# Double-buffering the split Q/K parts by head pair, with merged stacking DMAs and per-buffer completion semaphores

A Trainium2 kernel in raw Bass, reviewed for correctness before it was run.

## The reference

~~~python
import numpy as np
import jax
import jax.numpy as jnp
def _softmax(x, axis=-1):
    return jax.nn.softmax(x, axis=axis)
def _gelu(x):
    return jax.nn.gelu(x, approximate=True)
def _silu(x):
    return jax.nn.silu(x)
def _sigmoid(x):
    return jax.nn.sigmoid(x)
def _layernorm(x, axis=-1, eps=1e-05):
    m = jnp.mean(x, axis=axis, keepdims=True)
    v = jnp.var(x, axis=axis, keepdims=True)
    return (x - m) / jnp.sqrt(v + eps)
def _scatter_add(tgt, idx, src, axis=0):
    return tgt.at[idx].add(src)
def _segment_sum(src, seg, n):
    return jax.ops.segment_sum(src, seg, n)
kernel_name = 'mk_seq_postln_d1_jaxref_r8_bbc902'
def setup_inputs(seed: int=0):
    np.random.seed(seed)
    _w = jnp.asarray
    def _L0_attn_setup():
        import jax, jax.numpy as jnp
        import numpy as np
        B, N, D = (4, 256, 128)
        H, HD = (16, 64)
        MAX_SEQ = 512
        INNER = H * HD
        def _rope_tables(n, head_dim):
            inv_freq = 1.0 / 10000.0 ** (jnp.arange(0, head_dim, 2, dtype=jnp.float32) / head_dim)
            pos = jnp.arange(n, dtype=jnp.float32)
            ang = pos[:, None] * inv_freq[None, :]
            return (jnp.sin(ang), jnp.cos(ang))
        key = jax.random.key(seed)
        ks = jax.random.split(key, 5)
        s = 0.02
        return {'x': jax.random.normal(ks[0], (B, N, D), dtype=jnp.float32), 'ln_gamma': jnp.ones((D,), jnp.float32), 'ln_beta': jnp.zeros((D,), jnp.float32), 'w_qkv': jax.random.normal(ks[1], (D, 3 * INNER), dtype=jnp.float32) * s, 'w_out': jax.random.normal(ks[2], (INNER, D), dtype=jnp.float32) * s, 'b_out': jnp.zeros((D,), jnp.float32)}
    _L0_attn_in = _L0_attn_setup()
    def _L0_ffn_setup():
        import jax, jax.numpy as jnp
        import numpy as np
        TOPK = 4
        key = jax.random.key(seed)
        ks = jax.random.split(key, 9)
        B, T, D = (4, 256, 128)
        E, H = (32, 128)
        HS = H * TOPK
        s = lambda k, shape, fan: jax.random.normal(k, shape, dtype=jnp.float32) / np.sqrt(fan)
        return {'x': jax.random.normal(ks[0], (B, T, D), dtype=jnp.float32), 'router_w': s(ks[1], (E, D), D), 'router_bias': jnp.zeros((E,), dtype=jnp.float32), 'gate_w': s(ks[2], (E, H, D), D), 'up_w': s(ks[3], (E, H, D), D), 'down_w': s(ks[4], (E, D, H), H), 'sgate_w': s(ks[5], (HS, D), D), 'sup_w': s(ks[6], (HS, D), D), 'sdown_w': s(ks[7], (D, HS), HS)}
    _L0_ffn_in = _L0_ffn_setup()
    _d = {'L0_attn_x': _L0_attn_in['x'], 'L0_attn_ln_gamma': _L0_attn_in['ln_gamma'], 'L0_attn_ln_beta': _L0_attn_in['ln_beta'], 'L0_attn_w_qkv': _L0_attn_in['w_qkv'], 'L0_attn_w_out': _L0_attn_in['w_out'], 'L0_attn_b_out': _L0_attn_in['b_out'], 'L0_ffn_router_w': _L0_ffn_in['router_w'], 'L0_ffn_router_bias': _L0_ffn_in['router_bias'], 'L0_ffn_gate_w': _L0_ffn_in['gate_w'], 'L0_ffn_up_w': _L0_ffn_in['up_w'], 'L0_ffn_down_w': _L0_ffn_in['down_w'], 'L0_ffn_sgate_w': _L0_ffn_in['sgate_w'], 'L0_ffn_sup_w': _L0_ffn_in['sup_w'], 'L0_ffn_sdown_w': _L0_ffn_in['sdown_w']}
    _x0 = _d['L0_attn_x']
    _d['L0_attn_x'] = jax.random.normal(jax.random.fold_in(jax.random.key(seed), 1), (4, 512, 128), dtype=_x0.dtype)
    del _x0
    return _d
def reference(L0_attn_x, L0_attn_ln_gamma, L0_attn_ln_beta, L0_attn_w_qkv, L0_attn_w_out, L0_attn_b_out, L0_ffn_router_w, L0_ffn_router_bias, L0_ffn_gate_w, L0_ffn_up_w, L0_ffn_down_w, L0_ffn_sgate_w, L0_ffn_sup_w, L0_ffn_sdown_w):
    def _L0_attn_ref(x, ln_gamma, ln_beta, w_qkv, w_out, b_out):
        import jax, jax.numpy as jnp
        import numpy as np
        B, N, D = (4, 256, 128)
        H, HD = (16, 64)
        MAX_SEQ = 512
        INNER = H * HD
        def _rope_tables(n, head_dim):
            inv_freq = 1.0 / 10000.0 ** (jnp.arange(0, head_dim, 2, dtype=jnp.float32) / head_dim)
            pos = jnp.arange(n, dtype=jnp.float32)
            ang = pos[:, None] * inv_freq[None, :]
            return (jnp.sin(ang), jnp.cos(ang))
        b, n, d = x.shape
        mu = jnp.mean(x, axis=-1, keepdims=True)
        var = jnp.var(x, axis=-1, keepdims=True)
        xn = (x - mu) / jnp.sqrt(var + 1e-05) * ln_gamma + ln_beta
        qkv = xn @ w_qkv
        q, k, v = jnp.split(qkv, 3, axis=-1)
        def to_heads(t):
            return t.reshape(b, n, H, HD).transpose(0, 2, 1, 3)
        q, k, v = (to_heads(q), to_heads(k), to_heads(v))
        sin, cos = _rope_tables(n, HD)
        sin = sin[None, None]
        cos = cos[None, None]
        half = HD // 2
        def rotate(t):
            t1, t2 = (t[..., :half], t[..., half:])
            return jnp.concatenate([t1 * cos - t2 * sin, t2 * cos + t1 * sin], axis=-1)
        qr, kr = (rotate(q), rotate(k))
        scale = HD ** (-0.5)
        scores = jnp.einsum('bhid,bhjd->bhij', qr, kr) * scale
        probs = jax.nn.softmax(scores, axis=-1)
        out = jnp.einsum('bhij,bhjd->bhid', probs, v)
        out = out.transpose(0, 2, 1, 3).reshape(b, n, INNER)
        return out @ w_out + b_out
    def _L0_ffn_ref(x, router_w, router_bias, gate_w, up_w, down_w, sgate_w, sup_w, sdown_w):
        import jax, jax.numpy as jnp
        import numpy as np
        TOPK = 4
        B, T, D = x.shape
        flat = x.reshape(B * T, D)
        logits = flat.astype(jnp.float32) @ router_w.T + router_bias
        scores = jax.nn.softmax(logits, axis=-1)
        topk_scores, topk_idx = jax.lax.top_k(scores, TOPK)
        topk_scores = topk_scores / jnp.clip(topk_scores.sum(axis=-1, keepdims=True), 1e-12, None)
        h = jax.nn.silu(jnp.einsum('nd,ehd->neh', flat, gate_w)) * jnp.einsum('nd,ehd->neh', flat, up_w)
        expert_out = jnp.einsum('neh,edh->ned', h, down_w)
        sel = jnp.take_along_axis(expert_out, topk_idx[:, :, None], axis=1)
        out = (sel * topk_scores.astype(flat.dtype)[:, :, None]).sum(axis=1)
        out = out + jax.nn.silu(flat @ sgate_w.T) * (flat @ sup_w.T) @ sdown_w.T
        return out.reshape(B, T, D)
    x = L0_attn_x
    x = _layernorm(x + _L0_attn_ref(x, L0_attn_ln_gamma, L0_attn_ln_beta, L0_attn_w_qkv, L0_attn_w_out, L0_attn_b_out), axis=-1)
    x = _layernorm(x + _L0_ffn_ref(x, L0_ffn_router_w, L0_ffn_router_bias, L0_ffn_gate_w, L0_ffn_up_w, L0_ffn_down_w, L0_ffn_sgate_w, L0_ffn_sup_w, L0_ffn_sdown_w), axis=-1)
    return x
_drawn_inputs = setup_inputs
def setup_inputs(seed=0):
    import zlib
    import numpy as np
    out = dict(_drawn_inputs(seed))
    spreads = {'L0_attn_ln_gamma': (1.0, 0.2),
     'L0_attn_ln_beta': (0.0, 0.1),
     'L0_attn_b_out': (0.0, 0.1),
     'L0_ffn_router_bias': (0.0, 0.1)}
    factors = {}
    for name, (base, spread) in spreads.items():
        noise = np.random.default_rng([zlib.crc32(name.encode()), seed]).standard_normal(out[name].shape)
        drawn = base * np.exp(spread * noise) if base else spread * noise
        out[name] = jnp.asarray(drawn.astype(out[name].dtype))
    for name, factor in factors.items():
        out[name] = (out[name] * factor).astype(out[name].dtype)
    return out
~~~

## The kernel before

This version passed the check below.

Parts that the change does not touch are left out, as marked.

~~~python
from contextlib import ExitStack
import numpy as np
import concourse.bass as bass
from concourse import mybir
F32 = mybir.dt.float32
F32R = mybir.dt.float32r
ALU = mybir.AluOpType
ACT = mybir.ActivationFunctionType
AX_X = mybir.AxisListType.X
P = 128
BATCH, SEQ, D = 4, 512, 128
HEADS, HEAD_DIM = 16, 64
TILES = SEQ // P
PAIRS = HEADS // 2
HEAD_SLOTS = BATCH * HEADS
EXPERTS, HIDDEN, TOP_K = 32, 128, 4
SHARED = 4
BLOCKS = EXPERTS + SHARED
ITEMS = BLOCKS * BATCH
EPS = 1e-5
HALF = HEAD_DIM // 2
def positive(eng, sem, value):
# ... lines 23 to 35 left out
def layer_program(nc, x, gamma, beta, wqkv, wout, bout, rope, router_w, router_b, ffn_w, out):
    with ExitStack() as ctx:
        def sb(name, shape, dt=F32):
            return ctx.enter_context(nc.sbuf_tensor(name, shape, dt))
        def sem(name):
            return ctx.enter_context(nc.semaphore(name))
        psum = ctx.enter_context(nc.psum_tensor("psum", [P, 8, 512], F32))
        ident = sb("ident", [P, P])
        gamma_c = sb("gamma_c", [P, 1])
        beta_c = sb("beta_c", [P, 1])
        eps_c = sb("eps_c", [P, 1])
        ones_c = sb("ones_c", [P, 1])
        bout_row = sb("bout_row", [P, D])
        rbias_row = sb("rbias_row", [P, EXPERTS])
        router_sb = sb("router_sb", [D, EXPERTS])
        rope_sb = sb("rope_sb", [P, 2, 2, SEQ])
        x_tok = sb("x_tok", [P, BATCH * TILES, D])
        normed_tok = sb("normed_tok", [P, BATCH * TILES, D])
        stats = sb("stats", [P, BATCH * TILES, 6])
        mean_var = sb("mean_var", [P, BATCH * TILES, 2])
        std = sb("std", [P, BATCH * TILES, 1])
        xT = sb("xT", [P, BATCH, SEQ])
        xT_hi = sb("xT_hi", [P, BATCH, SEQ], F32R)
        xT_lo = sb("xT_lo", [P, BATCH, SEQ], F32R)
        wqkv_raw = sb("wqkv_raw", [P, 3, P])
        wqkv_hi = sb("wqkv_hi", [P, 3, P], F32R)
        wqkv_lo = sb("wqkv_lo", [P, 3, P], F32R)
        wout_sb = sb("wout_sb", [P, PAIRS, 2, D])
        qk_flat = sb("qk_flat", [P, 2, SEQ])
        qk_swap = sb("qk_swap", [P, 2, SEQ])
        qk_hi = sb("qk_hi", [P, 2, SEQ], F32R)
        qk_lo = sb("qk_lo", [P, 2, SEQ], F32R)
        stacks = sb("stacks", [P, 2, 2, 3, SEQ], F32R)
        v_flat = sb("v_flat", [P, SEQ])
        v_parts = sb("v_parts", [P, 4, 2, TILES, P], F32R)
        neg_max = sb("neg_max", [P, 4, TILES])
        row_sum = sb("row_sum", [P, 4, TILES])
        inv_sum = sb("inv_sum", [P, 4, TILES])
        probs = sb("probs", [P, 4, TILES, SEQ])
        probsT_hi = sb("probsT_hi", [P, TILES, SEQ], F32R)
        probsT_lo = sb("probsT_lo", [P, TILES, SEQ], F32R)
        headT = sb("headT", [P, 2, SEQ])
        logits = sb("logits", [P, 16, EXPERTS])
        row_stat = sb("row_stat", [P, 4, 16])
        SENT = EXPERTS + 4
        scores_r = sb("scores_r", [P, 16, SENT])
        marked = sb("marked", [P, 16, SENT])
        top8 = sb("top8", [P, 16, 8])
        weights_tok = probs[:, 0, :, :].rearrange("p t (a e) -> p (t a) e", e=P)
        weightsT = sb("weightsT", [P, BATCH, SEQ], F32R)
        ffn_raw = sb("ffn_raw", [P, 2, 3, P])
        ffn_hi = sb("ffn_hi", [P, 2, 3, P], F32R)
        ffn_lo = sb("ffn_lo", [P, 2, 3, P], F32R)
        pick = sb("pick", [P, BLOCKS])
        pick_wide = sb("pick_wide", [P, 2, P], F32R)
# ... lines 91 to 101 left out
        summed = sem("summed")
        stats_done = sem("stats_done")
        var_done = sem("var_done")
        std_done = sem("std_done")
        rstd_done = sem("rstd_done")
        normed = sem("normed")
        norm_turned = sem("norm_turned")
        xT_done = sem("xT_done")
        xT_hi_done = sem("xT_hi_done")
        xT_lo_done = sem("xT_lo_done")
        resid_done = sem("resid_done")
        out_done = sem("out_done")
        wqkv_in = sem("wqkv_in")
        wout_in = sem("wout_in")
        wq_staged = [sem(f"wqkv_staged{m}") for m in range(3)]
        wq_step = sem("wq_step")
        q_projected, k_projected, v_projected = sem("q_projected"), sem("k_projected"), sem("v_projected")
        q_flat_done, k_flat_done, v_flat_done = sem("q_flat_done"), sem("k_flat_done"), sem("v_flat_done")
        swapped = [sem("q_swapped"), sem("k_swapped")]
        rope_step = sem("rope_step")
        turned_by = [sem("q_turned_by"), sem("k_turned_by")]
        qk_hi_done = [sem("q_hi_done"), sem("k_hi_done")]
        rotated = [sem("q_rotated"), sem("k_rotated")]
        stacked = [sem("q_stacked"), sem("k_stacked")]
        v_turned = sem("v_turned")
        v_hi_done, v_lo_done = sem("v_hi_done"), sem("v_lo_done")
        scored = sem("scored")
        maxed = sem("maxed")
        exped = sem("exped")
        inverted = sem("inverted")
        probs_turned = sem("probs_turned")
        probsT_hi_done, probsT_lo_done = sem("probsT_hi_done"), sem("probsT_lo_done")
        mixed = sem("mixed")
        headT_done = sem("headT_done")
        head_projected = sem("head_projected")
        y_added = sem("y_added")
        r_logits = sem("r_logits")
        r_step = sem("r_step")
        r_exp = sem("r_exp")
        r_sent = sem("r_sent")
        weights_done = sem("weights_done")
        weights_turned = sem("weights_turned")
        weightsT_copied = sem("weightsT_copied")
        weightsT_done = sem("weightsT_done")
        pick_step = sem("pick_step")
        ffn_in = [sem("ffn_in0"), sem("ffn_in1")]
        ffn_step = sem("ffn_step")
# ... lines 149 to 158 left out
        CONSTS = 16 * 7
        block = ctx.enter_context(nc.Block())
        def tiles_of(b):
            return slice(TILES * b, TILES * (b + 1))
        @block.sync
        def _(sp):
            for b in range(BATCH):
                sp.dma_start(x_tok[:, tiles_of(b), :], x_dram[:, b, :, :]).then_inc(x_in[b], 16)
                if b == 0:
                    sp.dma_start(wqkv_raw[:], wqkv[:, 0, :, :]).then_inc(wqkv_in, 16)
                    sp.dma_start(wout_sb[:], wout).then_inc(wout_in, 16)
            sp.dma_start(gamma_c[:], gamma).then_inc(consts_in, 16)
            sp.dma_start(beta_c[:], beta).then_inc(consts_in, 16)
            sp.dma_start(rope_sb[:], rope).then_inc(consts_in, 16)
            sp.dma_start(bout_row[:], bout).then_inc(consts_in, 16)
            sp.dma_start(rbias_row[:], router_b).then_inc(consts_in, 16)
            sp.dma_start(router_sb[:], router_w).then_inc(consts_in, 16)
            sp.dma_start(ffn_raw[:], ffn_w[:, 0:2, :, :]).then_inc(consts_in, 16)
            def value(v):
                if not isinstance(v, int):
                    sp.compute_val(v)
                return v
            def wait_all(*waits):
                for s, v in [(s, value(v)) for s, v in waits]:
                    positive(sp, s, v)
            def swap(m, done, w):
                wait_all((done, w + 1), (rotated[m], w))
                for piece in range(4):
                    src = HALF * piece
                    dst = HALF * (piece ^ 1)
                    sp.dma_start(qk_swap[dst:dst + HALF, m, :], qk_flat[src:src + HALF, m, :])\
                        .then_inc(swapped[m], 16)
            def stack(m, w, buf):
                wait_all((rotated[m], w + 1), (scored, 8 * w - 8))
                for s in range(2):
                    rows = slice(HEAD_DIM * s, HEAD_DIM * (s + 1))
                    top, low = slice(0, HEAD_DIM), slice(HEAD_DIM, P)
                    moves = [(stacks[top, buf, s, m, :], qk_hi), (stacks[low, buf, s, m, :], qk_lo)]
                    if m == 1:
                        moves += [(stacks[top, buf, s, 2, :], qk_lo), (stacks[low, buf, s, 2, :], qk_hi)]
                    for dst, src in moves:
                        sp.dma_start(dst.bitcast(F32), src[rows, m, :].bitcast(F32)).then_inc(stacked[m], 16)
            def slot(h, r, live):
                if r % 2 == 1 and live(5):
                    swap(0, q_flat_done, 4 * h + (r + 5) // 2)
                if r % 2 == 0 and live(4):
                    swap(1, k_flat_done, 4 * h + (r + 4) // 2)
                if r % 2 == 0 and live(2):
                    w, buf = 4 * h + (r + 2) // 2, (r + 2) // 2 % 2
                    stack(0, w, buf)
                    stack(1, w, buf)
                if r == 0 and live(8):
                    nxt = value(h + 1)
                    for m in range(3):
                        sp.wait_ge(wq_staged[m], nxt)
                    sp.dma_start(wqkv_raw[:], wqkv[:, bass.ds(nxt, 1), :, :].rearrange("p a m n -> p (a m) n"))\
                        .then_inc(wqkv_in, 16)
            run_slots(sp, slot, HEAD_SLOTS, 5, 4)
            for par in range(2):
                sp.wait_ge(ffn_staged, par + 1)
                sp.dma_start(ffn_raw[:, par, :, :], ffn_w[:, 2 + par, :, :]).then_inc(ffn_in[par], 16)
            with sp.Fori(1, BLOCKS // 2 - 1) as h:
                for par in range(2):
                    block_no, count = value(2 * h + (2 + par)), value(2 * h + (par + 1))
                    sp.wait_ge(ffn_staged, count)
                    sp.dma_start(ffn_raw[:, par, :, :],
                                 ffn_w[:, bass.ds(block_no, 1), :, :].rearrange("p a m n -> p (a m) n"))\
                        .then_inc(ffn_in[par], 16)
            for b in range(BATCH):
                sp.wait_ge(normed, 2 * BATCH + b + 1)
                sp.dma_start(out_dram[:, b, :, :], normed_tok[:, tiles_of(b), :]).then_inc(out_done, 16)
            sp.wait_ge(out_done, 16 * BATCH)
        @block.tensor
        def _(pe):
            def three(dst, w_hi, w_lo, m_hi, m_lo, start=True, stop=True):
                nc.tensor.matmul(dst, w_lo, m_hi, start=start, stop=False)
                nc.tensor.matmul(dst, w_hi, m_lo, start=False, stop=False)
                return nc.tensor.matmul(dst, w_hi, m_hi, start=False, stop=stop)
            def turn_normed(norm):
                for b in range(BATCH):
                    pe.wait_ge(normed, BATCH * norm + b + 1)
                    for i in range(TILES):
                        mm = nc.tensor.transpose(psum[:, b, i * P:(i + 1) * P], normed_tok[:, TILES * b + i, :], ident[:])
                    mm.then_inc(norm_turned, 1)
            def turn_back(b):
                for i in range(TILES):
                    mm = nc.tensor.transpose(psum[:, 4 + b, i * P:(i + 1) * P], yT[:, b, i * P:(i + 1) * P], ident[:])
                mm.then_inc(back_turned, 1)
            pe.wait_ge(ident_step, 2)
            turn_normed(0)
            pe.wait_ge(xT_lo_done, BATCH)
            def slot(h, r, live):
                t = 8 * h + r
                for q in range(TILES):
                    c = 4 * t + q
                    if live(-2):
                        if q == 0:
                            pe.wait_ge(exped, 4 * (t - 1))
                        positive(pe, probsT_lo_done, c - 8 - 1)
                        for i in range(TILES):
                            mm = nc.tensor.transpose(psum[:, 2 + q % 2, i * P:(i + 1) * P],
                                                     probs[:, (r - 2) % 4, i, q * P:(q + 1) * P], ident[:])
                        mm.then_inc(probs_turned, 1)
                    if live(0):
                        if q == 0 and r % 2 == 0:
                            w = 4 * h + r // 2
                            pe.wait_ge(stacked[0], 64 * w + 64)
                            pe.wait_ge(stacked[1], 128 * w + 128)
                        positive(pe, exped, c - 1)
                        st = stacks[:, r // 2 % 2, r % 2]
                        lhs = st[:, 0, q * P:(q + 1) * P]
                        nc.tensor.matmul(psum[:, q % 2, :], lhs, st[:, 2, :], start=True, stop=False)
                        nc.tensor.matmul(psum[:, q % 2, :], lhs, st[:, 1, :], start=False, stop=True)\
                            .then_inc(scored, 1)
                    back = 2 if q >= 2 else 3
                    if live(-back):
                        j, rr = (q + 2) % 4, (r - back) % 8
                        pe.wait_ge(probsT_lo_done, c - 10 + 1)
                        if j == 0:
                            positive(pe, headT_done, t - back - 1)
                            pair = 4 * h + (r - back) // 2
                            pe.wait_ge(v_lo_done, pair + 1)
                        lhs = v_parts[:, rr // 2, rr % 2, j, :]
                        dst = psum[:, 4 + rr % 2, :]
                        nc.tensor.matmul(dst, lhs, probsT_lo[:, j, :], start=(j == 0), stop=False)
                        nc.tensor.matmul(dst, lhs, probsT_hi[:, j, :], start=False, stop=(j == 3))\
                            .then_inc(mixed, 1)
                    if r % 2 == 1 and live(5):
                        b = (r + 5) // 2 % 4
                        w = 4 * h + (r + 5) // 2
                        if q == 1:
                            positive(pe, v_lo_done, w - 1)
                            positive(pe, k_flat_done, w)
                            pe.wait_ge(wq_staged[0], h + 1 + (r + 5) // 8)
                            three(psum[:, 6, :], wqkv_hi[:, 0, :], wqkv_lo[:, 0, :], xT_hi[:, b, :],
                                  xT_lo[:, b, :]).then_inc(q_projected, 1)
                        if q == 3:
                            pe.wait_ge(q_flat_done, w + 1)
                            pe.wait_ge(wq_staged[1], h + 1 + (r + 5) // 8)
                            three(psum[:, 6, :], wqkv_hi[:, 1, :], wqkv_lo[:, 1, :], xT_hi[:, b, :],
                                  xT_lo[:, b, :]).then_inc(k_projected, 1)
                    if r % 2 == 0 and live(2):
                        b = (r + 2) // 2 % 4
                        w = 4 * h + (r + 2) // 2
# ... lines 303 to 307 left out
                        if q == 3:
# ... lines 309 to 312 left out
                            mm.then_inc(v_turned, 1)
                    if q == 3 and live(-3):
                        s = (r - 3) % 2
                        if isinstance(t, int) and t == 3:
                            pe.wait_ge(wout_in, 16)
                        pe.wait_ge(headT_done, t - 3 + 1)
                        positive(pe, y_added, t - 3)
                        weights = wout_sb[:, bass.ds(h + (r - 3) // 8, 1), s, :].rearrange("p a d -> p (a d)")
                        for i in range(TILES):
# ... lines 322 to 341 left out
            def ffn_slot(h, r, live):
                k, par, b = 8 * h + r, r // 4, r % 4
                if live(0):
                    if b == 0:
                        pe.wait_ge(ffn_staged, 2 * h + par + 1)
                    positive(pe, silu_done, k)
                    three(psum[:, 4, :], ffn_hi[:, par, 0, :], ffn_lo[:, par, 0, :], xT_hi[:, b, :],
                          xT_lo[:, b, :]).then_inc(gated, 1)
                    positive(pe, hidden_done, k)
                    three(psum[:, 5, :], ffn_hi[:, par, 1, :], ffn_lo[:, par, 1, :], xT_hi[:, b, :],
                          xT_lo[:, b, :]).then_inc(upped, 1)
                    if isinstance(k, int) and k < BATCH:
                        pe.wait_ge(weightsT_done, BATCH)
                    positive(pe, hidden_w_done, k)
                    nc.tensor.matmul(psum[:, 6, :], pick_wide[:, par, :], weightsT[:, b, :],
                                     start=True, stop=True).then_inc(spread, 1)
                if live(-2):
                    r2 = (r - 2) % 8
                    par2, b2 = r2 // 4, r2 % 4
                    first = isinstance(k, int) and k - 2 < BATCH
                    last = isinstance(k, int) and k - 2 >= ITEMS - BATCH
                    pe.wait_ge(hidden_lo_done, k - 2 + 1)
                    three(psum[:, b2, :], ffn_hi[:, par2, 2, :], ffn_lo[:, par2, 2, :], hidden_hi[:, r2 % 2, :],
# ... lines 365 to 371 left out
        def _(act):
            def norm_std(norm):
                for b in range(BATCH):
                    act.wait_ge(var_done, BATCH * norm + b + 1)
                    if norm == 0 and b == 0:
                        act.wait_ge(eps_set, 1)
                    nc.scalar.activation(std[:, tiles_of(b), :], mean_var[:, tiles_of(b), 1:2], ACT.Sqrt,
                                         bias=eps_c[:, 0:1]).then_inc(std_done, 1)
            def high_parts(norm):
                for b in range(BATCH):
                    act.wait_ge(xT_done, BATCH * norm + b + 1)
                    nc.scalar.activation(xT_hi[:, b, :], xT[:, b, :], ACT.Copy).then_inc(xT_hi_done, 1)
            norm_std(0)
            high_parts(0)
            def slot(h, r, live):
                t = 8 * h + r
                for q in range(TILES):
                    c = 4 * t + q
                    if live(-2):
                        act.wait_ge(probs_turned, c - 8 + 1)
                        positive(act, mixed, c - 8 - 3)
                        nc.scalar.activation(probsT_hi[:, q, :], psum[:, 2 + q % 2, :], ACT.Copy)\
                            .then_inc(probsT_hi_done, 1)
                    if live(0):
                        act.wait_ge(maxed, c + 1)
                        if q == 0:
                            positive(act, probs_turned, 4 * t - 12)
                        nc.scalar.activation(probs[:, r % 4, q, :], psum[:, q % 2, :], ACT.Exp,
                                             bias=neg_max[:, r % 4, q:q + 1],
                                             accum_out=row_sum[:, r % 4, q:q + 1]).then_inc(exped, 1)
                    if q == 1 and live(-3):
                        act.wait_ge(mixed, 4 * t - 8)
                        positive(act, head_projected, t - 3 - 1)
                        nc.scalar.activation(headT[:, (r - 3) % 2, :], psum[:, 4 + (r - 3) % 2, :], ACT.Copy)\
                            .then_inc(headT_done, 1)
                    if r % 2 == 1 and q == 2 and live(5):
                        w = 4 * h + (r + 5) // 2
                        act.wait_ge(q_projected, w + 1)
                        positive(act, rotated[0], w)
                        nc.scalar.activation(qk_flat[:, 0, :], psum[:, 6, :], ACT.Copy).then_inc(q_flat_done, 1)
                    if r % 2 == 0 and q == 0 and live(4):
                        w = 4 * h + (r + 4) // 2
                        act.wait_ge(k_projected, w + 1)
                        positive(act, rotated[1], w)
                        nc.scalar.activation(qk_flat[:, 1, :], psum[:, 6, :], ACT.Copy).then_inc(k_flat_done, 1)
                    if r % 2 == 0 and q == 2 and live(2):
                        w = 4 * h + (r + 2) // 2
                        act.wait_ge(v_projected, w + 1)
                        positive(act, v_turned, w)
                        nc.scalar.activation(v_flat[:], psum[:, 6, :], ACT.Copy).then_inc(v_flat_done, 1)
                    for m, when in ((0, r % 2 == 0 and q == 3 and live(4)), (1, r % 2 == 1 and q == 1 and live(3))):
                        if when:
                            w = 4 * h + (r + 4 - m) // 2
                            act.wait_ge(turned_by[m], w + 1)
                            positive(act, stacked[m], (64 + 64 * m) * w)
                            nc.scalar.activation(qk_hi[:, m, :], qk_flat[:, m, :], ACT.Copy)\
                                .then_inc(qk_hi_done[m], 1)
                    if r % 2 == 1 and q == 0 and live(1):
                        w, buf = 4 * h + (r + 1) // 2, (r + 1) // 2 % 4
                        act.wait_ge(v_turned, w + 1)
                        positive(act, mixed, 8 * w - 24)
                        nc.scalar.activation(
                            v_parts[:, buf, :, :, 0:HEAD_DIM].rearrange("p s i d -> p i s d"),
                            psum[:, 6, :].rearrange("p (i s d) -> p i s d", i=TILES, s=2),
                            ACT.Copy).then_inc(v_hi_done, 1)
            run_slots(act, slot, HEAD_SLOTS, 5, 4)
            norm_std(1)
            for b in range(BATCH):
                act.wait_ge(norm_turned, BATCH + b + 1)
                nc.scalar.activation(xT[:, b, :], psum[:, b, :], ACT.Copy).then_inc(xT_done, 1)
            high_parts(1)
            act.wait_ge(r_step, 3)
            nc.scalar.activation(scores_r[:, :, 0:EXPERTS], logits[:], ACT.Exp).then_inc(r_exp, 1)
            for b in range(BATCH):
                act.wait_ge(weights_turned, b + 1)
                nc.scalar.activation(weightsT[:, b, :], psum[:, b, :], ACT.Copy).then_inc(weightsT_copied, 1)
            def ffn_slot(h, r, live):
                k = 8 * h + r
                if live(0):
                    act.wait_ge(gated, k + 1)
                    positive(act, hidden_done, k - 1)
                    nc.scalar.activation(silu[:, r % 2, :], psum[:, 4, :], ACT.Silu).then_inc(silu_done, 1)
                if live(-1):
                    act.wait_ge(hidden_w_done, k)
                    positive(act, downed, k - 2)
                    nc.scalar.activation(hidden_hi[:, (r - 1) % 2, :], hidden_w[:, (r - 1) % 2, :], ACT.Copy)\
                        .then_inc(hidden_hi_done, 1)
            run_slots(act, ffn_slot, ITEMS, 0, 1)
            for b in range(BATCH):
                act.wait_ge(downed, ITEMS - BATCH + b + 1)
                nc.scalar.activation(yT[:, b, :], psum[:, b, :], ACT.Copy).then_inc(ffn_y_out, 1)
            norm_std(2)
        @block.vector
        def _(dve):
# ... lines 466 to 502 left out
            def slot(h, r, live):
                t = 8 * h + r
                for q in range(TILES):
                    c = 4 * t + q
                    if live(0):
                        dve.wait_ge(scored, c + 1)
                        if q == 0:
                            positive(dve, exped, 4 * t - 12)
                        nc.vector.tensor_reduce(neg_max[:, r % 4, q:q + 1], psum[:, q % 2, :], AX_X, ALU.max,
                                                negate=True).then_inc(maxed, 1)
                    if live(-2):
                        dve.wait_ge(probsT_hi_done, c - 8 + 1)
                        nc.vector.tensor_tensor(probsT_lo[:, q, :], psum[:, 2 + q % 2, :],
                                                probsT_hi[:, q, :].bitcast(F32), ALU.subtract)\
                            .then_inc(probsT_lo_done, 1)
                    if q == 0 and live(-1):
                        dve.wait_ge(exped, 4 * t)
                        positive(dve, y_added, t - 4)
                        nc.vector.reciprocal(inv_sum[:, (r - 1) % 4, :], row_sum[:, (r - 1) % 4, :])\
                            .then_inc(inverted, 1)
                    if q == 0 and r % 2 == 1 and live(1):
                        w, buf = 4 * h + (r + 1) // 2, (r + 1) // 2 % 4
                        dve.wait_ge(v_hi_done, w + 1)
                        for s in range(2):
                            ins = nc.vector.tensor_tensor(
                                v_parts[:, buf, s, :, HEAD_DIM:P],
                                psum[:, 6, :].rearrange("p (i s d) -> p i s d", i=TILES, s=2)[:, :, s, :],
                                v_parts[:, buf, s, :, 0:HEAD_DIM].bitcast(F32), ALU.subtract)
                        ins.then_inc(v_lo_done, 1)
                    if q == 1 and live(-4):
                        b = (r - 4) // 2 % 4
                        dve.wait_ge(head_projected, t - 3)
                        positive(dve, y_added, t - 4)
                        if isinstance(t, int) and t == 4:
                            dve.wait_ge(resid_done, 1)
                        for i in range(TILES):
# ... lines 539 to 587 left out
            nc.vector.tensor_copy(weights_tok[:, :, EXPERTS:2 * EXPERTS], chosen).then_inc(weights_done, 1)
            lo_rows = slice(EXPERTS, 2 * EXPERTS)
            for b in range(BATCH):
                dve.wait_ge(weightsT_copied, b + 1)
# ... lines 592 to 594 left out
            def ffn_slot(h, r, live):
                k = 8 * h + r
                if live(0):
# ... lines 598 to 602 left out
                    dve.wait_ge(hidden_done, k + 1)
                    positive(dve, hidden_lo_done, k - 1)
                    nc.vector.tensor_tensor(hidden_w[:, r % 2, :], psum[:, 6, :], hidden[:, r % 2, :], ALU.mult)\
                        .then_inc(hidden_w_done, 1)
# ... lines 607 to 610 left out
            for b in range(BATCH):
                norm_apply(2, b)
        @block.gpsimd
        def _(pool):
            nc.gpsimd.memset(ident[:], 0.0).then_inc(ident_step, 1)
            pool.wait_ge(ident_step, 1)
            nc.gpsimd.affine_select(out=ident[:], in_=ident[:], compare_op=ALU.not_equal, fill=1.0, base=0,
                                    pattern=[[-1, P]], channel_multiplier=1).then_inc(ident_step, 1)
            picks = [0]
            def pick_chain(ins):
                picks[0] += 1
                ins.then_inc(pick_step, 1)
                pool.wait_ge(pick_step, picks[0])
            pick_chain(nc.gpsimd.memset(pick[:], 0.0))
            for first in (0, EXPERTS):
                pick_chain(nc.gpsimd.affine_select(out=pick[:, 0:EXPERTS], in_=pick[:, 0:EXPERTS],
                                                   compare_op=ALU.not_equal, fill=1.0, base=-first,
                                                   pattern=[[-1, EXPERTS]], channel_multiplier=1))
            pick_chain(nc.gpsimd.affine_select(out=pick[:, EXPERTS:BLOCKS], in_=pick[:, EXPERTS:BLOCKS],
                                               compare_op=ALU.not_equal, fill=1.0, base=-2 * EXPERTS,
                                               pattern=[[0, SHARED]], channel_multiplier=1))
            nc.gpsimd.memset(scores_r[:, :, EXPERTS:SENT], -1.0).then_inc(r_sent, 1)
            pick_chain(nc.gpsimd.memset(ones_c[:], 1.0))
            rope_n, wq_n, ffn_n = [0], [0], [0]
            def split(hi, lo, raw, step, base, beside=None):
                one = ones_c[:, 0:1]
                if len(raw.shape) == 3:
                    one = one.rearrange("p (a b) -> p a b", a=1)
                nc.gpsimd.tensor_tensor(hi, raw, one.broadcast_to(list(raw.shape)), ALU.mult).then_inc(step, 1)
                if beside:
                    beside()
                pool.wait_ge(step, base + 1)
                return nc.gpsimd.tensor_tensor(lo, raw, hi.bitcast(F32), ALU.subtract)
            def stage_qkv(m, n):
                pool.wait_ge(wqkv_in, 16 * n + 16)
                used = (q_projected, k_projected, v_projected)[m]
                positive(pool, used, 4 * n)
                split(wqkv_hi[:, m, :], wqkv_lo[:, m, :], wqkv_raw[:, m, :], wq_step, 3 * n + m)\
                    .then_inc(wq_staged[m], 1)
            def rotate(m, w):
                done = (q_flat_done, k_flat_done)[m]
                pool.wait_ge(done, w + 1)
                pool.wait_ge(swapped[m], 64 * w + 64)
                nc.gpsimd.tensor_tensor(qk_flat[:, m, :], qk_flat[:, m, :], rope_sb[:, m, 0, :], ALU.mult)
                nc.gpsimd.tensor_tensor(qk_swap[:, m, :], qk_swap[:, m, :], rope_sb[:, m, 1, :], ALU.mult)\
                    .then_inc(rope_step, 1)
                pool.wait_ge(rope_step, 2 * w + m + 1)
                nc.gpsimd.tensor_tensor(qk_flat[:, m, :], qk_flat[:, m, :], qk_swap[:, m, :], ALU.add)\
                    .then_inc(turned_by[m], 1)
            def low_parts(m, w):
                pool.wait_ge(qk_hi_done[m], w + 1)
                nc.gpsimd.tensor_tensor(qk_lo[:, m, :], qk_flat[:, m, :], qk_hi[:, m, :].bitcast(F32),
                                        ALU.subtract).then_inc(rotated[m], 1)
            for m in range(3):
                stage_qkv(m, 0)
            pool.wait_ge(consts_in, CONSTS)
            pool.wait_ge(normed, BATCH)
            nc.gpsimd.tensor_tensor(x_tok[:], x_tok[:], bout_row[:].rearrange("p (a d) -> p a d", a=1)
                                    .broadcast_to([P, BATCH * TILES, D]), ALU.add).then_inc(resid_done, 1)
            def slot(h, r, live):
                t = 8 * h + r
                if r % 2 == 0 and live(4):
                    w = 4 * h + (r + 4) // 2
                    rotate(0, w)
                    rotate(1, w)
                    low_parts(0, w)
                    low_parts(1, w)
                if r == 2 and live(6):
                    stage_qkv(0, h + 1)
                    stage_qkv(1, h + 1)
                if r == 5 and live(0) and live(3):
                    stage_qkv(2, h + 1)
            run_slots(pool, slot, HEAD_SLOTS, 5, 4)
            pool.wait_ge(probs_turned, 4 * HEAD_SLOTS)
            nc.gpsimd.memset(weights_tok[:, :, 2 * EXPERTS:P], 0.0).then_inc(pick_step, 1)
            pool.wait_ge(pick_step, picks[0] + 1)
            nc.gpsimd.memset(weights_tok[:, :, 2 * EXPERTS:2 * EXPERTS + 1], 1.0).then_inc(r_sent, 1)
            def stage_block(h, par):
                e = 2 * h + par
                if isinstance(h, int) and h == 0:
                    pool.wait_ge(consts_in, CONSTS)
                else:
                    pool.wait_ge(ffn_in[par], 16 * h)
                positive(pool, downed, 4 * e - 4)
                def widen():
                    nc.gpsimd.tensor_copy(pick_wide[:, par, :], pick[:, bass.ds(e, 1)].broadcast_to([P, P]))
                split(ffn_hi[:, par, :, :], ffn_lo[:, par, :, :], ffn_raw[:, par, :, :], ffn_step, e, widen)\
                    .then_inc(ffn_staged, 1)
            stage_block(0, 0)
            stage_block(0, 1)
            def ffn_slot(h, r, live):
                k, par = 8 * h + r, r // 4
                if live(0):
                    pool.wait_ge(hidden_hi_done, k + 1)
                    nc.gpsimd.tensor_tensor(hidden_lo[:, r % 2, :], hidden_w[:, r % 2, :],
                                            hidden_hi[:, r % 2, :].bitcast(F32), ALU.subtract)\
                        .then_inc(hidden_lo_done, 1)
                if r % 4 == 0 and live(4) and (not isinstance(h, int) or h > 0 or par == 1):
                    if par == 0:
                        stage_block(h, 1)
# ... lines 711 to 713 left out
def rope_tables():
    inv_freq = (np.float32(1.0) / np.float32(10000.0) ** (np.arange(0, HEAD_DIM, 2, dtype=np.float32) / np.float32(HEAD_DIM)))
    ang = np.arange(SEQ, dtype=np.float32)[None, :] * inv_freq.astype(np.float32)[:, None]
    cos, sin = np.cos(ang), np.sin(ang)
    cos = np.concatenate([cos] * 4, 0)
    sin = np.concatenate([-sin, sin] * 2, 0)
    k = np.stack([cos, sin], 1)
    return np.ascontiguousarray(np.stack([k * np.float32(HEAD_DIM ** -0.5), k], 1).astype(np.float32))
def kernel(**inputs):
    import numpy as _np
# ... lines 724 to 727 left out
    wqkv = a["L0_attn_w_qkv"].reshape(D, 3, PAIRS, P).transpose(0, 2, 1, 3)
    wo = a["L0_attn_w_out"].reshape(PAIRS, 2, HEAD_DIM, D).transpose(2, 0, 1, 3)
    wo = _np.concatenate([wo, wo], 0)
    gate = _np.concatenate([a["L0_ffn_gate_w"], a["L0_ffn_sgate_w"].reshape(SHARED, HIDDEN, D)], 0).transpose(2, 0, 1)
    up = _np.concatenate([a["L0_ffn_up_w"], a["L0_ffn_sup_w"].reshape(SHARED, HIDDEN, D)], 0).transpose(2, 0, 1)
    down = _np.concatenate([a["L0_ffn_down_w"].transpose(2, 0, 1),
                            a["L0_ffn_sdown_w"].reshape(D, SHARED, HIDDEN).transpose(2, 1, 0)], 1)
    ffn = _np.stack([gate, up, down], 2)
    arrays = {
        "x": a["L0_attn_x"],
# ... lines 738 to 749 left out
    args = [nc.dram_tensor(k, v.shape, _mybir.dt.from_np(v.dtype), kind="ExternalInput").ap()
            for k, v in arrays.items()]
    out = nc.dram_tensor("out_0", (BATCH, SEQ, D), _mybir.dt.float32, kind="ExternalOutput").ap()
# ... lines 753 to 756 left out
~~~

## The change

The change lets the next head pair's Q and K be split into high and low parts while the previous pair's parts are still being copied into `stacks`. `qk_hi` and `qk_lo` gain a two-deep buffer dimension indexed by pair parity. Q and K rows that land side by side now move in one DMA, so a pair needs 8 stacking DMAs instead of 12, and completion is counted per buffer. The K high-part copy on the scalar engine moves one quarter later, and weight staging on GpSimd moves ahead of the rotation.

~~~diff
--- before.py
+++ after.py
@@ -62,10 +62,10 @@
         wqkv_lo = sb("wqkv_lo", [P, 3, P], F32R)
         wout_sb = sb("wout_sb", [P, PAIRS, 2, D])
         qk_flat = sb("qk_flat", [P, 2, SEQ])
         qk_swap = sb("qk_swap", [P, 2, SEQ])
-        qk_hi = sb("qk_hi", [P, 2, SEQ], F32R)
-        qk_lo = sb("qk_lo", [P, 2, SEQ], F32R)
+        qk_hi = sb("qk_hi", [P, 2, 2, SEQ], F32R)
+        qk_lo = sb("qk_lo", [P, 2, 2, SEQ], F32R)
         stacks = sb("stacks", [P, 2, 2, 3, SEQ], F32R)
         v_flat = sb("v_flat", [P, SEQ])
         v_parts = sb("v_parts", [P, 4, 2, TILES, P], F32R)
         neg_max = sb("neg_max", [P, 4, TILES])
@@ -121,9 +121,9 @@
         rope_step = sem("rope_step")
         turned_by = [sem("q_turned_by"), sem("k_turned_by")]
         qk_hi_done = [sem("q_hi_done"), sem("k_hi_done")]
         rotated = [sem("q_rotated"), sem("k_rotated")]
-        stacked = [sem("q_stacked"), sem("k_stacked")]
+        stacked = [sem("stacked0"), sem("stacked1")]
         v_turned = sem("v_turned")
         v_hi_done, v_lo_done = sem("v_hi_done"), sem("v_lo_done")
         scored = sem("scored")
         maxed = sem("maxed")
@@ -187,27 +187,26 @@
                     src = HALF * piece
                     dst = HALF * (piece ^ 1)
                     sp.dma_start(qk_swap[dst:dst + HALF, m, :], qk_flat[src:src + HALF, m, :])\
                         .then_inc(swapped[m], 16)
-            def stack(m, w, buf):
-                wait_all((rotated[m], w + 1), (scored, 8 * w - 8))
+            def stack(w, buf):
+                wait_all((rotated[0], w + 1), (rotated[1], w + 1), (scored, 8 * w - 8))
+                top, low = slice(0, HEAD_DIM), slice(HEAD_DIM, P)
                 for s in range(2):
                     rows = slice(HEAD_DIM * s, HEAD_DIM * (s + 1))
-                    top, low = slice(0, HEAD_DIM), slice(HEAD_DIM, P)
-                    moves = [(stacks[top, buf, s, m, :], qk_hi), (stacks[low, buf, s, m, :], qk_lo)]
-                    if m == 1:
-                        moves += [(stacks[top, buf, s, 2, :], qk_lo), (stacks[low, buf, s, 2, :], qk_hi)]
-                    for dst, src in moves:
-                        sp.dma_start(dst.bitcast(F32), src[rows, m, :].bitcast(F32)).then_inc(stacked[m], 16)
+                    for dst, src in ((stacks[top, buf, s, 0:2, :], qk_hi[rows, buf, :, :]),
+                                     (stacks[low, buf, s, 0:2, :], qk_lo[rows, buf, :, :]),
+                                     (stacks[top, buf, s, 2, :], qk_lo[rows, buf, 1, :]),
+                                     (stacks[low, buf, s, 2, :], qk_hi[rows, buf, 1, :])):
+                        sp.dma_start(dst.bitcast(F32), src.bitcast(F32)).then_inc(stacked[buf], 16)
             def slot(h, r, live):
                 if r % 2 == 1 and live(5):
                     swap(0, q_flat_done, 4 * h + (r + 5) // 2)
                 if r % 2 == 0 and live(4):
                     swap(1, k_flat_done, 4 * h + (r + 4) // 2)
                 if r % 2 == 0 and live(2):
                     w, buf = 4 * h + (r + 2) // 2, (r + 2) // 2 % 2
-                    stack(0, w, buf)
-                    stack(1, w, buf)
+                    stack(w, buf)
                 if r == 0 and live(8):
                     nxt = value(h + 1)
                     for m in range(3):
                         sp.wait_ge(wq_staged[m], nxt)
@@ -260,11 +259,9 @@
                                                      probs[:, (r - 2) % 4, i, q * P:(q + 1) * P], ident[:])
                         mm.then_inc(probs_turned, 1)
                     if live(0):
                         if q == 0 and r % 2 == 0:
-                            w = 4 * h + r // 2
-                            pe.wait_ge(stacked[0], 64 * w + 64)
-                            pe.wait_ge(stacked[1], 128 * w + 128)
+                            pe.wait_ge(stacked[r // 2 % 2], 128 * (2 * h + r // 4 + 1))
                         positive(pe, exped, c - 1)
                         st = stacks[:, r // 2 % 2, r % 2]
                         lhs = st[:, 0, q * P:(q + 1) * P]
                         nc.tensor.matmul(psum[:, q % 2, :], lhs, st[:, 2, :], start=True, stop=False)
@@ -418,14 +415,15 @@
                         w = 4 * h + (r + 2) // 2
                         act.wait_ge(v_projected, w + 1)
                         positive(act, v_turned, w)
                         nc.scalar.activation(v_flat[:], psum[:, 6, :], ACT.Copy).then_inc(v_flat_done, 1)
-                    for m, when in ((0, r % 2 == 0 and q == 3 and live(4)), (1, r % 2 == 1 and q == 1 and live(3))):
+                    for m, when in ((0, r % 2 == 0 and q == 3 and live(4)), (1, r % 2 == 1 and q == 2 and live(3))):
                         if when:
                             w = 4 * h + (r + 4 - m) // 2
                             act.wait_ge(turned_by[m], w + 1)
-                            positive(act, stacked[m], (64 + 64 * m) * w)
-                            nc.scalar.activation(qk_hi[:, m, :], qk_flat[:, m, :], ACT.Copy)\
+                            buf = (r + 4 - m) // 2 % 2
+                            positive(act, stacked[buf], 128 * (2 * h + (r + 4 - m) // 4))
+                            nc.scalar.activation(qk_hi[:, buf, m, :], qk_flat[:, m, :], ACT.Copy)\
                                 .then_inc(qk_hi_done[m], 1)
                     if r % 2 == 1 and q == 0 and live(1):
                         w, buf = 4 * h + (r + 1) // 2, (r + 1) // 2 % 4
                         act.wait_ge(v_turned, w + 1)
@@ -656,11 +654,11 @@
                     .then_inc(rope_step, 1)
                 pool.wait_ge(rope_step, 2 * w + m + 1)
                 nc.gpsimd.tensor_tensor(qk_flat[:, m, :], qk_flat[:, m, :], qk_swap[:, m, :], ALU.add)\
                     .then_inc(turned_by[m], 1)
-            def low_parts(m, w):
+            def low_parts(m, w, buf):
                 pool.wait_ge(qk_hi_done[m], w + 1)
-                nc.gpsimd.tensor_tensor(qk_lo[:, m, :], qk_flat[:, m, :], qk_hi[:, m, :].bitcast(F32),
+                nc.gpsimd.tensor_tensor(qk_lo[:, buf, m, :], qk_flat[:, m, :], qk_hi[:, buf, m, :].bitcast(F32),
                                         ALU.subtract).then_inc(rotated[m], 1)
             for m in range(3):
                 stage_qkv(m, 0)
             pool.wait_ge(consts_in, CONSTS)
@@ -668,17 +666,17 @@
             nc.gpsimd.tensor_tensor(x_tok[:], x_tok[:], bout_row[:].rearrange("p (a d) -> p a d", a=1)
                                     .broadcast_to([P, BATCH * TILES, D]), ALU.add).then_inc(resid_done, 1)
             def slot(h, r, live):
                 t = 8 * h + r
-                if r % 2 == 0 and live(4):
-                    w = 4 * h + (r + 4) // 2
-                    rotate(0, w)
-                    rotate(1, w)
-                    low_parts(0, w)
-                    low_parts(1, w)
                 if r == 2 and live(6):
                     stage_qkv(0, h + 1)
                     stage_qkv(1, h + 1)
+                if r % 2 == 0 and live(4):
+                    w, buf = 4 * h + (r + 4) // 2, (r + 4) // 2 % 2
+                    rotate(0, w)
+                    rotate(1, w)
+                    low_parts(0, w, buf)
+                    low_parts(1, w, buf)
                 if r == 5 and live(0) and live(3):
                     stage_qkv(2, h + 1)
             run_slots(pool, slot, HEAD_SLOTS, 5, 4)
             pool.wait_ge(probs_turned, 4 * HEAD_SLOTS)
~~~

## The check

The check is the build for the chip, then a run in the instruction-level simulator with its race detector on. The run must end, and the outputs must be finite and agree with the reference within bounds. The ways it can end:

A. it passes
B. a data race: two accesses to the same memory (SBUF, PSUM or DRAM) that nothing orders, a PSUM bank conflict among them
C. a semaphore race: a wait that different increments can meet, or an increment or clear that is not ordered with a wait and can change what the wait sees
D. deadlock or hang: instructions wait on each other for ever, whether the build finds the cycle, the simulator stops, or the run times out
E. NaN or inf turns up in an output or on the way
F. wrong values: finite, but they differ from the reference by more than the check allows
G. a read of memory that was never written or still holds another tile's data, or an access out of bounds
H. the build refuses the kernel: no space, an operand or instruction that the hardware rules do not allow, or a check of the builder such as low-precision accumulation
I. the chip stops the program with an error

## The review, before the run

Notation: pair `w`, slot `t = 2w + s`, `buf = w % 2`.

**SBUF space (least trusted).** `qk_hi` and `qk_lo` grow by 4 KiB each per partition. The visible `sb(...)` declarations now sum to about 205.9 KiB: thirteen 8 KiB units (104), `stacks` 24, `v_parts` 16, `probs` 32, and about 30 for the rest. The Trainium skill's SBUF page leaves roughly 208 KiB after the DMA-descriptor scratch. `silu`, `hidden`, `hidden_w`, `hidden_hi`, `hidden_lo` and `yT` are declared in lines not shown and would need 28 KiB if separate. The earlier version sat at 197.9 KiB without them, so most of them must already be views of dead buffers, as `weights_tok` is of `probs`. If `hidden_hi` and `hidden_lo` are separate allocations, the total is about 214 KiB and the build refuses. If they are views of `qk_hi`, their shape breaks. No visible line closes this.

**Counts on `stacked`.** `stack(w, buf)` issues 2 × 4 DMAs of 16, so 128 per pair. Each buffer is used every second pair.
- PE waits for `128 * (2 * h + r // 4 + 1)`, which is 128·(w//2 + 1) for `w = 4h + r//2`. Correct.
- ACT waits for `128 * (2 * h + (r + 4 - m) // 4)`, which is 128·(w//2), so stack w−2 has landed.
- In the prologue, w = 0 and w = 1 give 0, which `positive` presumably skips.

**Semaphore ambiguity.** Stack w+2 increments the same semaphore only after `scored >= 8w + 8`. Those scores follow PE's wait on stack w. Stack w also needs both `rotated` counts at w+1, hence both ACT copies for w, so ACT's waits cannot be met by stack w's own increments. Pairs w and w+1 may overlap in flight, but they use different semaphores. Safe.

**`qk_hi` / `qk_lo` reuse.** The ACT write of pair w follows stack w−2 by the wait above. Pool writes `qk_lo` after `qk_hi_done[m] >= w + 1`, so it inherits that order. Pool's read of the old `qk_hi` precedes stack w−2 through `rotated`. Safe.

**`qk_flat`, `qk_swap`.** They stay single-buffered and are still guarded by `rotated[m] >= w` before being overwritten. These waits did not depend on the old `stacked` wait. Safe.

**`stacks`.** The overwrite waits for `scored >= 8w - 8`, exactly the end of pair w−2. Safe.

**Deadlock through the K copy at `q == 2`.** ACT at r=3, q=2 needs the score from PE at r=3, q=2. PE passes q=1 there only with `wq_staged[0] >= h + 2`. Under the old Pool order, staging at r=2 came after `low_parts(1)`, which needs this same ACT copy, and that would close a cycle.

The change puts staging first. It needs `q_projected` and `k_projected` ≥ 4h+4, from PE slot 1 at q=1 and q=3, plus the raw weights SP loads in slot 0. `k_projected` needs ACT's q_flat copy at slot 1, q=2, which needs `low_parts(0, 4h+2)` from Pool slot 0. None of this reaches PE slot 3.

Pool slot 0's `low_parts(1, 4h+2)` needs ACT slot 1, q=2, which is also earlier. V staging at r=5 follows ACT slot 5, q=2 and feeds PE at r=6. No cycle.

**ACT order within q=2.** The q_flat copy comes before the K high copy. It waits on `low_parts(0, w-1)`, which Pool issues before `low_parts(1, w-1)`, so neither blocks the other.

**Edges.** The last K copy is t=59, giving w=31, matching Pool at t=58. The first is t=−3, giving w=0.

**Shapes and values.** `stacks[top, buf, s, 0:2, :]` and `qk_hi[rows, buf, :, :]` are both [64, 2, 512]. Rows 0, 1 and 2 receive the same hi/lo combination as before, so the numerics do not change. Every row is written before PE reads it.

**Staging order.** `wq_step` still counts 3n+m in order, and `rope_step` still counts 2w+m+1. Safe.

Chances: A 73%, B 4%, C 2%, D 5%, E 1%, F 2%, G 1%, H 11%, I 1%.

Forecast: A.

## The result

The version passed the check.

## An earlier try

An earlier version of this change failed with a semaphore race:

~~~text
SemaphoreRace: SP (I-382) increments semaphore 141:stacked from 3968 to 3984 and is not ordered after PE (I-1891)'s wait for it >= 3968, which can be met by SP (I-371) (incremented it to 3856), SP (I-372) (incremented it to 3872), SP (I-373) (incremented it to 3888), SP (I-374) (incremented it to 3904), SP (I-375) (incremented it to 3920), SP (I-376) (incremented it to 3936), SP (I-377) (incremented it to 3952), SP (I-378) (incremented it to 3968) and also by SP (I-372) (incremented it to 3872), SP (I-373) (incremented it to 3888), SP (I-374) (incremented it to 3904), SP (I-375) (incremented it to 3920), SP (I-376) (incremented it to 3936), SP (I-377) (incremented it to 3952), SP (I-378) (incremented it to 3968) and this update: on hardware the wait may pass after either.
~~~

From that version to this one:

~~~diff
--- before.py
+++ after.py
@@ -116,19 +116,19 @@
         wq_staged = [sem(f"wqkv_staged{m}") for m in range(3)]
         wq_step = sem("wq_step")
         q_projected, k_projected, v_projected = sem("q_projected"), sem("k_projected"), sem("v_projected")
         q_flat_done, k_flat_done, v_flat_done = sem("q_flat_done"), sem("k_flat_done"), sem("v_flat_done")
         swapped = [sem("q_swapped"), sem("k_swapped")]
         rope_step = sem("rope_step")
         turned_by = [sem("q_turned_by"), sem("k_turned_by")]
         qk_hi_done = [sem("q_hi_done"), sem("k_hi_done")]
         rotated = [sem("q_rotated"), sem("k_rotated")]
-        stacked = sem("stacked")
+        stacked = [sem("stacked0"), sem("stacked1")]
         v_turned = sem("v_turned")
         v_hi_done, v_lo_done = sem("v_hi_done"), sem("v_lo_done")
         scored = sem("scored")
         maxed = sem("maxed")
         exped = sem("exped")
         inverted = sem("inverted")
         probs_turned = sem("probs_turned")
         probsT_hi_done, probsT_lo_done = sem("probsT_hi_done"), sem("probsT_lo_done")
         mixed = sem("mixed")
@@ -191,19 +191,19 @@
             def stack(w, buf):
                 wait_all((rotated[0], w + 1), (rotated[1], w + 1), (scored, 8 * w - 8))
                 top, low = slice(0, HEAD_DIM), slice(HEAD_DIM, P)
                 for s in range(2):
                     rows = slice(HEAD_DIM * s, HEAD_DIM * (s + 1))
                     for dst, src in ((stacks[top, buf, s, 0:2, :], qk_hi[rows, buf, :, :]),
                                      (stacks[low, buf, s, 0:2, :], qk_lo[rows, buf, :, :]),
                                      (stacks[top, buf, s, 2, :], qk_lo[rows, buf, 1, :]),
                                      (stacks[low, buf, s, 2, :], qk_hi[rows, buf, 1, :])):
-                        sp.dma_start(dst.bitcast(F32), src.bitcast(F32)).then_inc(stacked, 16)
+                        sp.dma_start(dst.bitcast(F32), src.bitcast(F32)).then_inc(stacked[buf], 16)
             def slot(h, r, live):
                 if r % 2 == 1 and live(5):
                     swap(0, q_flat_done, 4 * h + (r + 5) // 2)
                 if r % 2 == 0 and live(4):
                     swap(1, k_flat_done, 4 * h + (r + 4) // 2)
                 if r % 2 == 0 and live(2):
                     w, buf = 4 * h + (r + 2) // 2, (r + 2) // 2 % 2
                     stack(w, buf)
                 if r == 0 and live(8):
@@ -254,20 +254,19 @@
                         if q == 0:
                             pe.wait_ge(exped, 4 * (t - 1))
                         positive(pe, probsT_lo_done, c - 8 - 1)
                         for i in range(TILES):
                             mm = nc.tensor.transpose(psum[:, 2 + q % 2, i * P:(i + 1) * P],
                                                      probs[:, (r - 2) % 4, i, q * P:(q + 1) * P], ident[:])
                         mm.then_inc(probs_turned, 1)
                     if live(0):
                         if q == 0 and r % 2 == 0:
-                            w = 4 * h + r // 2
-                            pe.wait_ge(stacked, 128 * w + 128)
+                            pe.wait_ge(stacked[r // 2 % 2], 128 * (2 * h + r // 4 + 1))
                         positive(pe, exped, c - 1)
                         st = stacks[:, r // 2 % 2, r % 2]
                         lhs = st[:, 0, q * P:(q + 1) * P]
                         nc.tensor.matmul(psum[:, q % 2, :], lhs, st[:, 2, :], start=True, stop=False)
                         nc.tensor.matmul(psum[:, q % 2, :], lhs, st[:, 1, :], start=False, stop=True)\
                             .then_inc(scored, 1)
                     back = 2 if q >= 2 else 3
                     if live(-back):
                         j, rr = (q + 2) % 4, (r - back) % 8
@@ -415,20 +414,21 @@
                     if r % 2 == 0 and q == 2 and live(2):
                         w = 4 * h + (r + 2) // 2
                         act.wait_ge(v_projected, w + 1)
                         positive(act, v_turned, w)
                         nc.scalar.activation(v_flat[:], psum[:, 6, :], ACT.Copy).then_inc(v_flat_done, 1)
                     for m, when in ((0, r % 2 == 0 and q == 3 and live(4)), (1, r % 2 == 1 and q == 2 and live(3))):
                         if when:
                             w = 4 * h + (r + 4 - m) // 2
                             act.wait_ge(turned_by[m], w + 1)
-                            positive(act, stacked, 128 * w - 128)
-                            nc.scalar.activation(qk_hi[:, (r + 4 - m) // 2 % 2, m, :], qk_flat[:, m, :], ACT.Copy)\
+                            buf = (r + 4 - m) // 2 % 2
+                            positive(act, stacked[buf], 128 * (2 * h + (r + 4 - m) // 4))
+                            nc.scalar.activation(qk_hi[:, buf, m, :], qk_flat[:, m, :], ACT.Copy)\
                                 .then_inc(qk_hi_done[m], 1)
                     if r % 2 == 1 and q == 0 and live(1):
                         w, buf = 4 * h + (r + 1) // 2, (r + 1) // 2 % 4
                         act.wait_ge(v_turned, w + 1)
                         positive(act, mixed, 8 * w - 24)
                         nc.scalar.activation(
                             v_parts[:, buf, :, :, 0:HEAD_DIM].rearrange("p s i d -> p i s d"),
                             psum[:, 6, :].rearrange("p (i s d) -> p i s d", i=TILES, s=2),
                             ACT.Copy).then_inc(v_hi_done, 1)
~~~

## Which parts matter

Each of these was run through the same check:

- the change without its part at lines 66 to 67 (from `qk_hi = sb("qk_hi", [P, 2, SEQ], F32R)`) of the kernel before: was refused by the build ("IndexError: too many indices for AP: access pattern is 3-dimensional, but 4 were indexed /   line 215, in _: run_slots(sp, slot, HEAD_SLOTS, 5, 4) /   line 30, in run_slots: slot(n // 8, n % 8, lambda k, n=n: 0 <= n + k < total)")

## Why

**Completion counts on `stacked`.** This is the place the evidence decides. The earlier try had the same buffers and merged DMAs, but one `stacked` semaphore for both parities. Its PE wait was `pe.wait_ge(stacked, 128 * w + 128)`, so 3968 is the wait for pair w = 30. I-371 to I-378, which take the count from 3840 to 3968, are that pair's eight DMAs. I-382, from 3968 to 3984, is the first DMA of pair 31.

Pair 31's DMAs wait for `(scored, 8 * w - 8)`, which is 240, the scores of pairs 0 to 29. Nothing there says that PE has passed its wait for pair 30. Pair 31's increments could therefore fill the count while a DMA of pair 30 was still in flight. The simulator says: "on hardware the wait may pass after either."

By the same count, the earlier ACT wait, `positive(act, stacked, 128 * w - 128)`, had stack w−1 possibly in flight on the same semaphore. The report does not name it.

Now each DMA ends in `.then_inc(stacked[buf], 16)`. The next user of that semaphore after pair w is pair w+2. Its gate is `scored` ≥ 8(w+2) − 8 = 8w + 8, a count that PE reaches only after its own wait for pair w. The eight DMAs of one pair share a semaphore safely, because PE waits for their full total and no other increments can be in flight on it.

ACT's wait, `128 * (2 * h + (r + 4 - m) // 4)`, is closed by another path. The next increments on that semaphore are stack w's. They need both `rotated` counts, hence both ACT copies of pair w, which come after that wait.

**Reuse of `qk_hi` and `qk_lo`.** ACT writes a half for pair w only after stack w−2 has landed. Pool writes `qk_lo` after `qk_hi_done[m]` reaches w + 1 and inherits that order. The earlier try had the same two buffers with a single semaphore, and the check reported the race above.

**Pool order and the K copy.** ACT's K high-part copy moved from `q == 1` to `q == 2`, and Pool now stages weights before it rotates at r = 2. The two belong together.
- In PE's code at r = 3, the wait for `wq_staged[0]` at h + 2 stands in the q = 1 block, before the q = 2 scores.
- In ACT's code at r = 3, the K copy for pair 4h + 3 stands after the q = 2 `ACT.Exp`, which needs those scores through `maxed`.
- In the old Pool code at r = 2, `low_parts(1, w)`, which waits for that copy, stands before `stage_qkv(0, h + 1)`.

PE would wait for Pool's staging, Pool for ACT's copy, and ACT for PE's scores. With staging first, the staging at r = 2 waits only for the Q and K projections that PE makes by r = 1 and for the raw weights SP loads at r = 0, and neither needs work of slot r = 3. The new copy position with the old Pool order is not run. Both moves were already in the earlier try.

**Shapes and space.** Source and destination of a merged DMA are both [64, 2, 512], and rows 0 to 2 of `stacks` receive the same parts as before. The run with the old `qk_hi` and `qk_lo` declarations was refused with an IndexError, which shows only that the declaration and the four-index uses go together. The extra 8 KiB per partition fits, since the build passed.

**Not settled.** No run shows the effect of the Pool reorder or the copy's move alone, nor whether the change saves time.

## On a chip

The Trainium skill's DMA page says that a DMA runs on up to sixteen engines that finish independently and are counted by its semaphore, and that DMAs are not ordered with each other, so on a chip the order rests on the per-buffer counts together with the `scored` and `rotated` gates, which the code supplies. The pass does not show what the eight DMAs of a pair, four of them merged, cost in time, and nothing shown covers how the float32r parts round on silicon.

## The review in hindsight

The forecast was right. The deciding step was "Stack w+2 increments the same semaphore only after `scored >= 8w + 8`", followed by "Pairs w and w+1 may overlap in flight, but they use different semaphores." That is exactly what separates this version from the earlier try, and the closing argument for ACT's wait is also the right one.

The deadlock section traced the K copy against the staging order with real slots and found why the two moves belong together. No run contradicts it.

The point left open was SBUF space. It was named least trusted and build refusal got 11%, on a sum that depended on declarations in left-out lines; the build settled it. A semaphore race, the way the earlier try failed, got 2%, after an argument that rightly closed it for this version.

## What to carry to other kernels

When a buffer is doubled so that two groups of DMAs can be in flight, check whether they still increment one semaphore. A cumulative wait that was exact with one group in flight can become ambiguous, because the later group can fill the earlier group's count. Give each buffer its own semaphore, then show that the next increment on it is ordered after every wait for the previous count, as the `scored` gate does here for PE and the `rotated` gate does for ACT.
